# A change to a kernel

A Trainium2 kernel in raw Bass. Each change is traced through the code before it is run; then its result is given, and at the end why.

## The inputs

From the reference program:

~~~python
kernel_name = 'mk_vit_tower_cls_d1_tok_img768_r4_b27b77'
~~~

The reference program's inputs, by name, type and shape:

~~~text
x: float32 [64, 3, 224, 224]
cls_tok: float32 [1, 1, 192]
L0_tok_W_proj: float32 [192, 768]
L0_tok_b_proj: float32 [192]
L0_attn_wq: float32 [4, 192, 192]
L0_attn_wk: float32 [4, 192, 192]
L0_attn_wv: float32 [4, 192, 192]
L0_attn_wo: float32 [4, 192, 192]
L0_attn_w_gate: float32 [192, 768]
L0_attn_w_up: float32 [192, 768]
L0_ffn_gate_w: float32 [192, 4]
L0_ffn_gate_b: float32 [4]
L0_ffn_gate_center: float32 [4]
L0_ffn_w1: float32 [4, 192, 768]
L0_ffn_b1: float32 [4, 768]
L0_ffn_w2: float32 [4, 768, 192]
L0_ffn_b2: float32 [4, 192]
~~~

## The kernel

This version passes the check below. Parts that the changes do not touch are left out, as marked.

~~~python
from contextlib import ExitStack
import concourse.bass as bass
from concourse import mybir
F32 = mybir.dt.float32
F16 = mybir.dt.float16
U32 = mybir.dt.uint32
I32 = mybir.dt.int32
ALU = mybir.AluOpType
ACT = mybir.ActivationFunctionType
AX_X = mybir.AxisListType.X
IMGS = 64
PAIR = 2
STEPS = IMGS // PAIR
TOK = 197
TP = PAIR * TOK
D = 192
KB = 96
DB = D // KB
PATCH = 768
PKT = PATCH // 128
Z_BLOCKS = ((0, 128), (128, D - 128))
E = 4
HD = 16
G = E * D // KB
HG = KB // HD
HU = HG // 2
HP = HG // 2
QKP = E * D // 128
OB = E * D // 128
TERMS = ((0, 0), (1, 0), (1, 1), (2, 1), (3, 2), (4, 2), (4, 3), (5, 3))
KS, QS = 3, 2
VW = 2 * HD + 1
WIN = 64
# ... lines 34 to 47 stand in the diff
MASK_ID = 16384.0
LN_EPS = 1e-5
TOKENS = IMGS * TOK
# ... lines 51 to 54 left out
CAP = TOKENS + TS
# ... lines 56 to 60 left out
TPP = TP + 128 - ROWS[1]
W1N, W2N = 2 * 2 * HID, 2 * HM * D
WREC = W1N + W2N
def tile_of(tt):
# ... lines 65 to 71 stand in the diff
              masks, before, ids0, fill, table, out):
    rec_d = nc.dram_tensor("rec_d", (REC_ROWS, REC), F32, kind="Internal").ap()
    wx_d = nc.dram_tensor("wx_d", (E, 128, WREC), F16, kind="Internal").ap()
    bx_d = nc.dram_tensor("bx_d", (E, 2, D), F16, kind="Internal").ap()
    with ExitStack() as ctx:
        def sb(name, shape, dt=F32):
            return ctx.enter_context(nc.sbuf_tensor(name, shape, dt))
        attention = ExitStack()
        def sb1(name, shape, dt=F32):
            return attention.enter_context(nc.sbuf_tensor(name, shape, dt))
        def sem(name):
            return ctx.enter_context(nc.semaphore(name))
        ident_s = sb("ident_s", [128, 128])
# ... lines 85 to 89 left out
        wqkv_s = sb1("wqkv_s", [128, 2, 3, 2, E * D], F16)
        wgu_s = sb1("wgu_s", [128, 2, OB, 2 * D], F16)
        w1_s = sb1("w1_s", [128, 2, 2, E, HID], F16)
        w2_s = sb1("w2_s", [128, 2, E, HM, D], F16)
        gate_s = sb1("gate_s", [128, 2, 2, E], F16)
        b2_s = sb1("b2_s", [E, 2, D], F16)
        tok_bias_s = sb1("tok_bias_s", [128, 2, D])
# ... lines 97 to 103 stand in the diff
        z = sb1("z", [128, 4, D])
        rec = sb1("rec", [128, 4, REC])
        h, z2 = rec[:, :, 0:D], rec[:, :, D:IDC]
        rec_id = rec[:].bitcast(U32)[:, :, IDC]
        zt1 = sb1("zt1", [128, 3, TP], F16)
        zt2 = sb1("zt2", [128, 3, TPP], F16)
# ... lines 110 to 114 left out
        qt_f = sb1("qt_f", [128, 2 * QKP * TP], F16)
        kt_f = sb1("kt_f", [128, max(2 * QKP * TP, 2 * G * 2 * D)], F16)
        stacks_f = sb1("stacks_f", [128, (KS * HG + QS * HP) * TP], F16)
        v_f = sb1("v_f", [128, PAIR * 3 * E * 12 * VW], F16)
        qt = qt_f[:].rearrange("p (g s t) -> p g s t", s=2, g=QKP)
        kt = kt_f[:, 0:2 * QKP * TP].rearrange("p (g s t) -> p g s t", s=2, g=QKP)
        kst = stacks_f[:, 0:KS * HG * TP].rearrange("p (b h t) -> p b h t", b=KS, h=HG)
# ... lines 122 to 139 stand in the diff
        o_e = w2_s[:].rearrange("p s e m d -> p (s e m d)").bitcast(F32)[:, 0:2 * 4 * 2 * D].rearrange(
            "p (b t d) -> p b t d", b=2, t=4)
        lg = sb1("lg", [128, 4, E])
        top = sb1("top", [128, 4, 1])
        onehot = sb1("onehot", [128, 4, E], F16)
# ... lines 145 to 151 left out
        x_raw = sb1("x_raw", [128, PKT, TP])[:]
        bank = [ctx.enter_context(nc.psum_tensor(f"bank{n}", [128, 512], F32)) for n in range(8)]
        const_in = sem("const_in")
        stage_in = sem("stage_in")
        x_in = sem("x_in")
        y_out = sem("y_out")
        split_hi = sem("split_hi")
        split_lo = sem("split_lo")
        merge_mm = sem("merge_mm")
# ... lines 161 to 167 stand in the diff
        nums = sorted(s.num for s in S.values())
        assert nums == list(range(nums[0], nums[0] + len(nums)))
        per_turn = range(nums[0], nums[-1] + 1)
# ... lines 171 to 193 left out
        def product(psum, passes):
            for n, (stat, mov) in enumerate(passes):
                mm = nc.tensor.matmul(psum, stat, mov, start=(n == 0), stop=(n == len(passes) - 1))
            return mm
        PATCH_BANK, PATCH_PARTS = 7, 6
# ... lines 199 to 205 stand in the diff
            return bank[PROJ_BANK[n]][:, 0:2 * D if proj[n][0] == "v" else TP]
        def proj_target(n, part):
            kind, j = proj[n]
            if kind == "v":
                half, img, _, _ = tile_of(j // 2)
                return v[:, img, 2 * half, 24 * (j % 2):24 * (j % 2) + 24, part * HD:part * HD + HD]
            return (kt if kind == "k" else qt)[:, j, part, :]
# ... lines 213 to 217 left out
        def project_in(pe, n):
            kind, j = proj[n]
            if kind == "v":
                _, _, c0, _ = tile_of(j // 2)
# ... lines 222 to 228 left out
            product(proj_psum(n), passes).then_inc(S["proj_mm"], 1)
        def project_hi(act, n, first=0):
            act.wait_ge(S["proj_mm"], n - first + 1)
            nc.scalar.activation(proj_target(n, 0), proj_src(n), ACT.Copy, scale=proj_scale(n)
                                 ).then_inc(S["proj_hi"], 1)
        def project_lo(dve, n, first=0):
            dve.wait_ge(S["proj_hi"], n - first + 1)
            nc.vector.scalar_tensor_tensor(out=proj_target(n, 1), in0=proj_src(n), scalar=proj_scale(n),
                                           in1=proj_target(n, 0), op0=ALU.mult, op1=ALU.subtract
                                           ).then_inc(S["proj_lo"], 1)
        def stack_queries(sp, g, done):
            j0, p = place_of(g)
            for b in range(3):
                sp.dma_start(qst[32 * b:32 * b + 32, g % QS], qt[32 * p:32 * p + 32, j0:j0 + HP, (0, 0, 1)[b]]
                             ).then_inc(S[done], 16)
        def stack_keys(sp, g, done):
            j0, p = place_of(g)
            for b in range(3):
                for a in range(2):
                    r0, k0 = 32 * b + HD * a, 32 * p + HD * a
                    sp.dma_start(kst[r0:r0 + HD, g % KS, a:HG:2], kt[k0:k0 + HD, j0:j0 + HP, (0, 1, 0)[b]]
                                 ).then_inc(S[done], 16)
        def patch_part(pe, n):
            tt, part = divmod(n, PATCH_PARTS)
            _, _, c0, rows = tile_of(tt)
# ... lines 254 to 258 left out
            for p in range(size * part, size * part + size):
                mm = nc.tensor.matmul(patch_psum(tt), *passes[p], start=(p == 0), stop=(p == len(passes) - 1))
            if part == PATCH_PARTS - 1:
                mm.then_inc(S["patch_mm"], 1)
        def turn(pe, z, ready, b, blk, done):
            f0, fn = Z_BLOCKS[blk]
            for tt in range(4):
                _, _, c0, rows = tile_of(tt)
                if blk == 0:
                    pe.wait_ge(S[ready], tt + 1)
                mm = nc.tensor.transpose(bank[b][0:fn, c0:c0 + rows], z[0:rows, tt, f0:f0 + fn],
                                         ident_s[0:rows, 0:rows])
            mm.then_inc(S[done], 1)
        def high_of(act, b, blk, target, done, his):
            fn = Z_BLOCKS[blk][1]
            act.wait_ge(S[done], blk + 1)
            nc.scalar.copy(target[0:fn, 2 * blk, 0:TP], bank[b][0:fn, 0:TP]).then_inc(S[his], 1)
# ... lines 276 to 288 left out
        def moments(chain, src, tt):
            half, img, _, rows = tile_of(tt)
# ... lines 291 to 301 left out
        def normalise(dve, times, src, z, ready, tt):
            half, _, _, rows = tile_of(tt)
# ... lines 304 to 312 left out
        def logits(b):
            for tt in range(4):
                c0 = tile_of(tt)[2]
                mm = product(bank[b][:, E * tt:E * tt + E],
# ... lines 317 to 371 left out
        with nc.Block() as block:
            @block.sync
            def _(sp):
# ... lines 375 to 401 left out
            def _(act):
# ... lines 403 to 413 left out
            def _(dve):
                for n, (stage, c0, cols, rows, _, target, scale, _) in enumerate(splits):
                    dve.wait_ge(split_hi, n + 1)
                    nc.vector.scalar_tensor_tensor(out=target(1), in0=stage[0:rows, c0:c0 + cols],
                                                   scalar=scale, in1=target(0), op0=ALU.mult,
                                                   op1=ALU.subtract).then_inc(split_lo, 1)
                for g in range(OB):
                    dve.wait_ge(split_hi, len(splits) + g + 1)
                    nc.vector.scalar_tensor_tensor(out=wgu_s[:, 1, g, :], in0=bank[g][:, 0:2 * D],
                                                   scalar=WSCALE, in1=wgu_s[:, 0, g, :], op0=ALU.mult,
                                                   op1=ALU.subtract).then_inc(split_lo, 1)
                dve.wait_ge(split_hi, len(splits) + OB + 1)
                nc.vector.tensor_tensor(x_s[:, 1], x_raw, x_s[:, 0], ALU.subtract).then_inc(split_lo, 1)
# ... lines 427 to 432 left out
            def _(pe):
                pe.wait_ge(const_in, 16 * 2)
                for g in range(OB):
                    parts = [(m, e, k) for m, (b, e) in enumerate(TERMS) if b == g for k in range(DB)]
                    for n, (m, e, k) in enumerate(parts):
                        mm = nc.tensor.matmul(bank[g][:, 0:2 * D], wo_raw[:, k, m, :], wgu_raw[:, e * DB + k, :],
                                              start=(n == 0), stop=(n == len(parts) - 1))
                    mm.then_inc(merge_mm, 1)
        with nc.Block() as block:
            @block.sync
            def _(sp):
                sp.dma_start(x_raw, x_t[1]).then_inc(x_in, 16)
                sp.wait_ge(wx_out, 16 * (3 * E + 2))
                sp.wait_ge(S["dve_zeroed"], 1)
                sp.wait_ge(S["proj_lo"], 2 * HP)
                stack_queries(sp, 0, "stacked_next")
                stack_keys(sp, 0, "stacked_next")
                sp.wait_ge(S["stacked_next"], 16 * 9)
            @block.tensor
            def _(pe):
# ... lines 453 to 457 left out
                for n in range(NV, len(proj)):
                    before = [m for m in range(NV, n) if PROJ_BANK[m] == PROJ_BANK[n]]
                    if before:
                        pe.wait_ge(S["proj_lo"], before[-1] - NV + 1)
                    project_in(pe, n)
            @block.scalar
            def _(act):
# ... lines 465 to 468 left out
                act.wait_ge(x_in, 32)
# ... lines 470 to 472 left out
            def _(pool):
                inverse_std(pool, 0)
            @block.vector
            def _(dve):
                nc.vector.memset(stacks_f[:], 0.0).then_inc(S["dve_zeroed"], 1)
# ... lines 478 to 487 left out
                    low_of(dve, 4 + blk, blk, zt1, "z1t_hi", "z1t_lo")
                for n in range(NV, len(proj)):
                    project_lo(dve, n, NV)
# ... lines 491 to 500 stand in the diff
        SR, TR = 3, 3
        T_BANK, O_BANK, OT_BANK = SR, SR + TR, 7
        GU_BANKS = [u % SR for u in range(UNITS - SR, UNITS)] + [T_BANK] * (SR == 3)
# ... lines 504 to 520 stand in the diff
        Z2_MOMENTS, Z2_NORMS = {1: 0, 2: 1, 3: 2, 4: 3}, {6: (0, 1), 7: (2, 3)}
# ... lines 522 to 537 stand in the diff
            if 0 <= n < half:
                return range(n, n + PATCH_RATE)
            n -= PATCH_RATE * PATCH_GAP
            return range(n, n + PATCH_RATE) if half <= n < 2 * half else ()
        def ot_bank(e, blk):
            return bank[O_BANK if (e, blk) == (1, 1) else OT_BANK]
        with nc.Fori(0, STEPS, hint_back_edge=True) as i:
            with nc.Block(no_gpsimd_drain=True) as block:
                @block.sync
# ... lines 547 to 566 stand in the diff
                    stack_keys(sp, 0, "stacked_next")
                    sp.wait_ge(S["stacked_next"], 16 * 9)
# ... lines 569 to 635 stand in the diff
                        for tt in range(4):
                            _, _, c0, rows = tile_of(tt)
                            mm = nc.tensor.transpose(ot_bank(e, blk)[:, c0:c0 + rows],
                                                     o_e[0:rows, e, tt, 128 * blk:128 * blk + 128],
                                                     ident_s[0:rows, 0:rows])
                        mm.then_inc(S["ot_mm"], 1)
                    def gate_up(tt, b):
                        _, _, c0, rows = tile_of(tt)
                        for s, zi in ((0, 0), (0, 1), (1, 0)):
                            mm = nc.tensor.matmul(bank[GU_BANKS[tt]][0:rows, 0:2 * D], ot[:, b, zi, c0:c0 + rows],
# ... lines 646 to 648 left out
                    def gate_first(tt):
                        if tt == 0:
                            pe.wait_ge(S["ot_lo"], 3)
                        if tt < SR:
                            pe.wait_ge(S["p_ready"], UNITS - SR + tt + 1)
                        else:
                            pe.wait_ge(S["pt_lo"], UNITS)
                        for b in range(OB // 2):
                            gate_up(tt, b)
                    def project_next(n):
                        before = [m for m in range(NV, n) if PROJ_BANK[m] == PROJ_BANK[n]]
                        if n == NV:
                            pe.wait_ge(S["z1t_lo"], 2)
                        if before:
                            pe.wait_ge(S["proj_lo"], before[-1] + 1)
# ... lines 664 to 670 stand in the diff
                            scores(s)
                        for n in V_STEPS.get(s, ()):
                            before = [m for m in range(n) if PROJ_BANK[m] == PROJ_BANK[n]]
                            if before:
                                pe.wait_ge(S["proj_lo"], before[-1] + 1)
                            project_in(pe, n)
                        if s in Z2_TURNS:
                            if Z2_TURNS[s] == 0:
                                pe.wait_ge(S["proj_lo"], NV)
# ... lines 680 to 687 left out
                        for n in patch_at(s):
                            if n == 0:
                                pe.wait_ge(S["pos_read"], 1)
                                pe.wait_ge(S["x_lo"], 1)
# ... lines 692 to 721 left out
                    for tt in range(4):
                        for b in range(OB // 2, OB):
                            if tt == 0:
                                pe.wait_ge(S["ot_lo"], b + 1)
                            mm = gate_up(tt, b)
                        mm.then_inc(S["gu_mm"], 1)
# ... lines 728 to 732 left out
                def _(act):
                    def ot_high(e, blk):
                        act.wait_ge(S["ot_mm"], 3 * e + blk + 1)
                        nc.scalar.copy(ot[:, 3 * e + blk, 0, :], ot_bank(e, blk)[:, 0:TP]).then_inc(S["ot_hi"], 1)
                    def squash(tt):
                        rows = tile_of(tt)[3]
                        act.wait_ge(S["gu_mm"], tt + 1)
                        nc.scalar.activation(sig[0:rows, tt, :], bank[GU_BANKS[tt]][0:rows, 0:D], ACT.Tanh,
                                             scale=0.5 * INV).then_inc(S["sig_ready"], 1)
# ... lines 742 to 760 stand in the diff
                            ins.then_inc(S["p_ready"], 1)
                        for n in V_STEPS.get(s, ()):
                            project_hi(act, n)
                        if s - OT_HI in Z2_TURNS:
                            high_of(act, OT_BANK, Z2_TURNS[s - OT_HI], zt2, "z2t_mm", "z2t_hi")
                        if s - OT_HI in OT_STEPS:
# ... lines 767 to 769 left out
                    def cast_x(k):
                        if k == 0:
                            act.wait_ge(S["patch_mm"], 4)
                            act.wait_ge(x_in, 16 * i + 48)
                        nc.scalar.copy(x_s[:, 0, k], x_raw[:, k])
                    for g in range(G - 3, G):
                        act.wait_ge(S[f"stacked{g % 3}"], stacks_done(g))
# ... lines 777 to 790 left out
                def _(pool):
                    def divide(w):
# ... lines 793 to 796 left out
                        pool.wait_ge(S["o_copied"], w + 1)
                        nc.gpsimd.tensor_tensor(mine, o_raw[0:rows, w % 2, :, :, 0:HD],
                                                o_raw[0:rows, w % 2, :, :, HD:2 * HD],
                                                ALU.add).then_inc(S["o_summed"], 1)
                        pool.wait_ge(S["o_summed"], w + 1)
                        pool.wait_ge(S["o_rcp_ready"], w + 1)
# ... lines 803 to 815 stand in the diff
                @block.vector
                def _(dve):
# ... lines 818 to 824 stand in the diff
                    def invert_o(w):
                        rows = ROWS[w % 2]
                        dve.wait_ge(S["o_copied"], w + 1)
# ... lines 828 to 831 left out
                    def ot_low(e, blk):
                        dve.wait_ge(S["ot_hi"], 3 * e + blk + 1)
                        nc.vector.tensor_tensor(ot[:, 3 * e + blk, 1, :], ot_bank(e, blk)[:, 0:TP],
                                                ot[:, 3 * e + blk, 0, :], ALU.subtract).then_inc(S["ot_lo"], 1)
# ... lines 836 to 847 left out
                        nc.vector.tensor_tensor(h[0:rows, tt, :], h_in[0:rows, tt, :], gu, ALU.add)
                    for s in range(UNITS + LAG_LO):
                        w = window_at(s, LAG_OC)
# ... lines 851 to 879 stand in the diff
                        if s in Z2_MOMENTS:
                            moments(chain, h, Z2_MOMENTS[s])
                        for tt in Z2_NORMS.get(s, ()):
# ... lines 883 to 893 left out
                        done = [n for n in patch_at(s - PATCH_LAG) if (n + 1) % (2 * PATCH_PARTS) == 0]
# ... lines 895 to 924 left out
        with nc.Block() as block:
            @block.sync
            def _(sp):
                sp.wait_ge(wx_out, 16 * (3 * E + 2))
            @block.tensor
            def _(pe):
# ... lines 931 to 936 left out
            def _(act):
                act.wait_ge(x_in, 16 * (STEPS + 2))
# ... lines 939 to 941 left out
            def _(pool):
                inverse_std(pool, 0)
                scatter(pool)
                pool.wait_ge(scat, 64 * (STEPS + 1))
            @block.vector
            def _(dve):
# ... lines 948 to 1008 left out
        Z_BANK, H_BANK, HB, F_BANK = 0, 2, 3, 5
        def w1_of(j, s, blk, m):
            c0 = (2 * s + blk) * HID + 128 * m
            return wx_t[:, j % WS, c0:c0 + 128]
        def w2_of(j, s, m):
            c0 = W1N + (HM * s + m) * D
# ... lines 1015 to 1017 left out
        with nc.Block() as block:
            @block.sync
            def _(sp):
# ... lines 1021 to 1026 left out
                for j in range(NT):
                    r, w = j % RS, j % WS
                    row = sp.value_load(plan_i[0:1, j:j + 1], min_val=0, max_val=E * CAP)
# ... lines 1030 to 1043 left out
            def _(pe):
                def turn_tile(j):
# ... lines 1046 to 1048 left out
                    for blk in range(2):
                        for k in range(TK):
                            f0, fn = Z_BLOCKS[blk]
                            mm = nc.tensor.transpose(bank[Z_BANK + blk][0:fn, 128 * k:128 * k + 128],
# ... lines 1053 to 1085 left out
            def _(act):
# ... lines 1087 to 1105 left out
            def _(pool):
# ... lines 1107 to 1117 left out
            def _(dve):
                def zt_low(j):
                    dve.wait_ge(T["zt_hi"], 2 * j + 1)
                    nc.vector.tensor_tensor(zt_t[:, j % ZS, 1, :], bank[Z_BANK][:, 0:TS], zt_t[:, j % ZS, 0, :],
                                            ALU.subtract).then_inc(T["zt_lo"], 1)
                    dve.wait_ge(T["zt_hi"], 2 * j + 2)
                    nc.vector.tensor_tensor(zt_t[64:128, j % ZS, 2, :], bank[Z_BANK + 1][0:64, 0:TS],
                                            zt_t[0:64, j % ZS, 2, :], ALU.subtract).then_inc(T["zt_lo"], 1)
# ... lines 1126 to 1135 left out
                for j in range(NT):
                    for m in range(HM):
# ... lines 1138 to 1143 left out
                        nc.vector.tensor_tensor(ht[:, j % 2, 1, m, :], gel[:, a % GS, :], ht[:, j % 2, 0, m, :],
                                                ALU.subtract).then_inc(T["ht_lo"], 1)
# ... lines 1146 to 1150 left out
def layouts(x, cls_tok, L0_tok_W_proj, L0_tok_b_proj, L0_attn_wq, L0_attn_wk, L0_attn_wv, L0_attn_wo,
# ... lines 1152 to 1160 left out
    x_t = np.zeros((STEPS, 128, PKT, PAIR, TOK), f)
# ... lines 1162 to 1169 left out
    for g in range(G):
        j0, row = place_of(g)
        order[j0:j0 + HP, row] = HP * g + np.arange(HP)
    columns = (2 * HD * order.reshape(-1, 1) + np.arange(2 * HD)).reshape(-1)
    wq, wk, wv = (w.transpose(2, 0, 1).reshape(D, E * D) for w in (L0_attn_wq, L0_attn_wk, L0_attn_wv))
    wqkv = np.stack([packed(w) for w in (wq[:, columns], wk[:, columns], wv)], 1)
    wgu = np.concatenate([L0_attn_w_gate.T, L0_attn_w_up.T], 1)
    wo = np.zeros((D, 2 * E, 128), f)
    for m, (b, e) in enumerate(TERMS):
# ... lines 1179 to 1189 stand in the diff
    fill[:, REC:] = CAP * np.arange(E)
    c = np.ascontiguousarray
    return dict(
        x_t=x_t.reshape(STEPS, 128, PKT, TP),
# ... lines 1194 to 1206 left out
        masks=np.concatenate(masks, 1).astype(np.float16),
        before=np.stack([np.triu(np.ones((128, 128)), 1), np.ones((128, 128))], 1).astype(np.float16),
# ... lines 1209 to 1225 left out
~~~

## The check

Each version is built for the chip and then run in the instruction-level simulator with its race detector on. The run must end, and the outputs must be finite and agree with the reference within bounds. A version can fail by a data race, a semaphore race, a deadlock, NaN or inf, wrong values, a read of memory that it has not written, or a refusal by the build. The simulator fills memory that was never written with NaN and refuses most reads of bytes that still belong to an earlier tile.

## Change 1, to the kernel above

~~~diff
--- before.py
+++ after.py
@@ -34,14 +34,18 @@
 HID = 768
 HM = HID // 128
 ROWS = (128, TOK - 128)
-QW = (0, 128)
-EDGE = 4
-KW0 = (0, TOK - 128 - EDGE)
-KWN = (128, 128 + EDGE)
-EDGE_STEP = EDGE
-PTN = (HU * 128, HU * (TOK - 128) + EDGE)
-PT2 = (HU + 1) * (TOK - 128)
-UNITS = G * 8
+REST = TOK - 3 * WIN
+UQ = (0, 128 + REST, 128)
+UK = (0, TOK - 128, 129 - WIN)
+UKN = (128, 128, 128 + REST - UK[2])
+RM = 65
+UROWS = (128, 128, RM)
+UHEADS = (HU, HU, 1)
+LATE = WIN + REST
+RQ = HG * PAIR
+ZQ = 3 * WIN + REST + WIN
+PER = 7
+UNITS = G * PER
 WSCALE = 256.0
 INV = 1.0 / WSCALE
 MASKED = 61440.0
@@ -65,7 +69,8 @@
     half, img = tt // 2, tt % 2
     return half, img, TOK * img + 128 * half, ROWS[half]
 def unit_of(u):
-    return u // 8, u // 4 % 2, u // 2 % 2, u % 2
+    g, r = divmod(u, PER)
+    return g, 0 if r < 4 else 1 if r < 6 else 2, r // 2 % 2, r % 2
 def place_of(g):
     return HP * (g // 4), g % 4
 def vit_layer(nc, x_t, wp, tok_bias, wqkv, wo, wgu, gate_w, gate_bc, w1, b1, w2, b2, ident, mask_id,
@@ -97,7 +102,7 @@
         gate_bc_s = sb1("gate_bc_s", [128, 2, E])
         rank_s = sb1("rank_s", [128, E])
         mask_id_s = sb1("mask_id_s", [128, 128], F16)
-        masks_s = sb1("masks_s", [128, HU * sum(KWN)], F16)
+        masks_s = sb1("masks_s", [128, sum(h * n for h, n in zip(UHEADS, UKN))], F16)
         x_s = sb1("x_s", [128, 2, PKT, TP], F16)
         h_next = sb1("h_next", [128, 4, D])
         h_in = sb1("h_in", [128, 4, D])
@@ -122,18 +127,19 @@
         qst = stacks_f[:, KS * HG * TP:].rearrange("p (b h t) -> p b h t", b=QS, h=HP)
         v = v_f[:].rearrange("p (i n h c) -> p i n h c", i=PAIR, n=3, h=E * 12)
         XR, PR = 3, 4
-        OT_AT = PR * 2 * PT2 + XR * 256
-        p_s = sb1("p_s", [128, XR * HU * KWN[1]])
+        p_s = sb1("p_s", [128, XR * HU * 128])
         sig = p_s[:, 0:4 * D].rearrange("p (t d) -> p t d", t=4)
         smin = sb1("smin", [128, XR, HU])
-        pt_f = sb1("pt_f", [128, PR * 2 * HU * KWN[1]], F16)
+        pt_f = sb1("pt_f", [128, PR * 2 * HU * 128], F16)
         pt = pt_f[:].rearrange("p (r s n) -> p r s n", r=PR, s=2)
-        pt_late = w1_s[:].rearrange("p s b e n -> p (s b e n)")[:, 0:PR * 2 * PT2].rearrange(
-            "p (r s n) -> p r s n", r=PR, s=2)
-        edges = w1_s[:].rearrange("p s b e n -> p (s b e n)")[:, PR * 2 * PT2:PR * 2 * PT2 + XR * 256].bitcast(
-            F32).rearrange("p (r n) -> p r n", r=XR)
-        ot = w1_s[:].rearrange("p s b e n -> p (s b e n)")[:, OT_AT:OT_AT + 2 * OB * TP].rearrange(
-            "p (b c t) -> p b c t", b=OB, c=2)
+        freed = w1_s[:].rearrange("p s b e n -> p (s b e n)")
+        freed2 = w2_s[:].rearrange("p s e m d -> p (s e m d)")
+        PL_N, OT_N, QZ_N, RT_N = PR * 2 * HG * LATE, 2 * OB * TP, QS * HP * PAIR * ZQ, 2 * RQ * LATE
+        pt_late = freed[:, 0:PL_N].rearrange("p (r s h q) -> p r s h q", r=PR, s=2, h=HG)
+        ot = freed[:, PL_N:PL_N + OT_N].rearrange("p (b c t) -> p b c t", b=OB, c=2)
+        q_zeros = freed[:, PL_N + OT_N:PL_N + OT_N + QZ_N].rearrange("p (b h i n) -> p b h i n", b=QS, h=HP, i=PAIR)
+        OE_N = 2 * 2 * 4 * 2 * D
+        pt_rest = freed2[:, OE_N:OE_N + RT_N].rearrange("p (s h q) -> p s h q", s=2, h=RQ)
         gated = pt_f[:, 0:8 * D].bitcast(F32).rearrange("p (t d) -> p t d", t=4)
         o_raw = sb1("o_raw", [128, 2, PAIR, HG, VW])
         o_rcp = sb1("o_rcp", [128, 2, PAIR, HG, 1])
@@ -161,7 +167,7 @@
         scat = sem("scat")
         wx_out = sem("wx_out")
         names = """patch_mm embedded z1_ready z2_ready z1t_mm z1t_hi z1t_lo z2t_mm z2t_hi z2t_lo var_ready rstd_ready
-            dve_zeroed proj_mm proj_hi proj_lo v_dup stacked_next stacked0 stacked1 stacked2 scores_mm min_ready p_ready edge_ready pt_mm pt_hi pt_lo pv_mm
+            dve_zeroed proj_mm proj_hi proj_lo v_dup0 v_dup1 q_spread stacked_next stacked0 stacked1 stacked2 scores_mm min_ready p_ready pt_mm pt_hi pt_lo pv_mm
             o_copied o_summed o_rcp_ready o_ready ot_mm ot_hi ot_lo gu_mm sig_ready dve_own h_moved
             tail_ready lg_mm lg_read onehot_ready pos_mm pos_read pos_ready x_lo""".split()
         S = {n: sem(n) for n in names}
@@ -199,7 +205,7 @@
         def patch_psum(tt):
             return bank[PATCH_BANK][0:tile_of(tt)[3], D * (tt % 2):D * (tt % 2) + D]
         qk = [(kind, j) for j in range(QKP) for kind in ("k", "q")]
-        proj = [("v", j) for j in (0, 2, 1, 3, 4, 6, 5, 7)] + qk
+        proj = [("v", j) for j in (0, 2, 4, 6, 1, 3, 5, 7)] + qk
         NV = 8
         PROJ_BANK = [3, 4, 5, 6, 7, 6, 7, 7] + [4, 5, 4, 5, 4, 5, 6, 4, 5, 6, 4, 5]
         def proj_psum(n):
@@ -491,10 +497,10 @@
                 nc.vector.memset(zt2[:], 0.0)
                 nc.vector.memset(rec[:], 0.0)
                 nc.vector.memset(early[:], FAR)
-                nc.vector.memset(v[:, :, 1], 0.0)
                 dve.wait_ge(wx_out, 16 * (3 * E + 2))
                 nc.vector.memset(pt_late, 0.0)
-                nc.vector.memset(edges, 0.0)
+                nc.vector.memset(q_zeros, 0.0)
+                nc.vector.memset(pt_rest, 0.0)
         nc.all_engine_barrier(sems_to_clear=per_turn)
         def stacks_done(g):
             return 16 * sum(9 if m > 0 else 0 for m in range(g % 3, g + 1, 3))
@@ -504,17 +510,24 @@
         def o_bank(rows):
             return bank[O_BANK][0:rows, 0:PAIR * HG * VW].rearrange("p (i h c) -> p i h c", i=PAIR, h=HG)
         def p_slot(u):
-            c0 = u % XR * HU * KWN[1]
-            return p_s[0:ROWS[unit_of(u)[1]], c0:c0 + HU * KWN[unit_of(u)[1]]]
+            kind = unit_of(u)[1]
+            c0 = u % XR * HU * 128
+            return p_s[0:UROWS[kind], c0:c0 + UHEADS[kind] * UKN[kind]]
+        def turned_probs(u):
+            kind, t = unit_of(u)[1], bank[T_BANK + u % TR]
+            if kind == 0:
+                return t[:, 0:HU * 128]
+            if kind == 1:
+                return t[:, 0:HG * WIN].rearrange("p (h q) -> p h q", h=HG)
+            return t[0:UKN[2], 0:RQ * REST].rearrange("p (h q) -> p h q", h=RQ)
         def probs(u, hl):
-            return pt_late[:, u % PR, hl] if unit_of(u)[1] else pt[:, u % PR, hl, 0:PTN[0]]
-        def turned_probs(u):
-            return bank[T_BANK + u % TR][:, 0:PTN[unit_of(u)[1]]]
-        def edge_of(u):
-            return u // 8 * 4 + u % 4
-        def split_heads(ap):
-            return ap.rearrange("p (h k) -> p h k", h=HU)
-        LAG_EDGE, LAG_T, LAG_HI, LAG_LO, LAG_PV = 1, 2, 3, 4, 5
+            kind = unit_of(u)[1]
+            if kind == 0:
+                return pt[:, u % PR, hl]
+            return pt_late[:, u % PR, hl, :, REST:LATE] if kind == 1 else pt_rest[0:UKN[2], hl, :, 0:REST]
+        def split_heads(ap, kind):
+            return ap.rearrange("p (h k) -> p h k", h=UHEADS[kind])
+        LAG_T, LAG_HI, LAG_LO, LAG_PV = 2, 3, 4, 5
         LAG_OC, LAG_OR = 6, 7
         LAG_V = 1
         V_STEPS = {0: (0, 1), 1: (2, 3), 2: (4,), 3: (5,), 4: (6,), 6: (7,)}
@@ -522,16 +535,18 @@
         Z2_TURNS = {9: 0, 12: 1}
         AT_LOGITS, AT_WEIGH, AT_CHOOSE, AT_COUNT, AT_PLACE, AT_RANK = 15, 16, 17, 19, 20, 21
         PATCH_STEP, PATCH_GAP, PATCH_LAG, PATCH_RATE = 22, 2, 1, 2
-        OT_STEPS = {41: 0, 44: 1, 47: 2}
+        OT_STEPS = {38: 0, 41: 1, 44: 2}
         OT_HI, OT_LO = 1, 2
-        Z1_MOMENTS, Z1_NORMS, Z1_TURNS = {40: 0, 42: 1, 44: 2, 46: 3}, {49: (0, 1), 50: (2, 3)}, {52: 0, 56: 1}
-        GU_STEPS = {65: 0}
+        Z1_MOMENTS, Z1_NORMS, Z1_TURNS = {37: 0, 39: 1, 41: 2, 43: 3}, {46: (0, 1), 47: (2, 3)}, {48: 0, 52: 1}
+        GU_STEPS = {57: 0}
         GATE_PROJ = (range(NV + 3, NV + 4), range(NV + 4, NV + 6), range(NV + 6, NV + 7), range(NV + 7, NV + 8))
         GATE_CAST = (range(0, 1), range(1, 3), range(3, 4), range(4, 6))
         PIPE = UNITS + LAG_PV
         def window_at(s, lag):
             u = s - lag
-            return u // 4 if 0 <= u < UNITS and u % 4 == 3 else None
+            return {3: 2 * (u // PER), 6: 2 * (u // PER) + 1}.get(u % PER) if 0 <= u < UNITS else None
+        def window_end(w):
+            return PER * (w // 2) + (PER if w % 2 else 4)
         def patch_at(s):
             half = 2 * PATCH_PARTS
             n = PATCH_RATE * (s - PATCH_STEP)
@@ -547,20 +562,26 @@
                 def _(sp):
                     stack_queries(sp, 1, "stacked1")
                     stack_keys(sp, 1, "stacked1")
+                    def copy_values(part):
+                        heads, done = slice(24 * part, 24 * part + 24), S[f"v_dup{part}"]
+                        k0, n0 = UK[2], 128 - UK[2]
+                        sp.dma_start(v[0:n0, :, 1, heads], v[k0:128, :, 0, heads]).then_inc(done, 16)
+                        sp.dma_start(v[n0:UKN[2], :, 1, heads], v[128 - UK[1]:128 - UK[1] + REST, :, 2, heads]
+                                     ).then_inc(done, 16)
                     sp.wait_ge(S["proj_lo"], 4)
-                    for j in range(HU):
-                        for img in range(PAIR):
-                            sp.dma_start(v[EDGE_STEP * j:EDGE_STEP * j + EDGE, img, 1, j::HU],
-                                         v[KW0[1]:KW0[1] + EDGE, img, 0, j::HU]).then_inc(S["v_dup"], 16)
+                    copy_values(0)
                     stack_keys(sp, 2, "stacked2")
-                    sp.wait_ge(S["x_lo"], 1)
-                    sp.dma_start(x_raw, x_t[(i + 2) % STEPS]).then_inc(x_in, 16)
+                    sp.wait_ge(S["proj_lo"], NV)
+                    copy_values(1)
                     for g in range(2, G):
-                        sp.wait_ge(S["scores_mm"], 8 * (g - QS + 1))
+                        sp.wait_ge(S["scores_mm"], PER * (g - QS + 1))
                         stack_queries(sp, g, f"stacked{g % 3}")
                         if g + 1 < G:
-                            sp.wait_ge(S["scores_mm"], 8 * (g + 1 - KS + 1))
+                            sp.wait_ge(S["scores_mm"], PER * (g + 1 - KS + 1))
                             stack_keys(sp, g + 1, f"stacked{(g + 1) % 3}")
+                        if g == 3:
+                            sp.wait_ge(S["x_lo"], 1)
+                            sp.dma_start(x_raw, x_t[(i + 2) % STEPS]).then_inc(x_in, 16)
                     sp.wait_ge(S["proj_lo"], NV + 2 * HP)
                     sp.wait_ge(S["scores_mm"], UNITS)
                     stack_queries(sp, 0, "stacked_next")
@@ -569,67 +590,83 @@
                 @block.tensor
                 def _(pe):
                     def scores(u):
-                        g, half, hh, img = unit_of(u)
-                        q0, rows = TOK * img + QW[half], ROWS[half]
-                        k0, kn = TOK * img + KW0[half], KWN[half]
-                        if u % 8 == 0 and g > 0:
+                        g, kind, hh, img = unit_of(u)
+                        rows, n = UROWS[kind], UHEADS[kind] * UKN[kind]
+                        if u % PER == 0 and g > 0:
                             pe.wait_ge(S[f"stacked{g % 3}"], stacks_done(g))
+                        if u % PER == 4:
+                            pe.wait_ge(S["q_spread"], 2 * g + 2)
                         if u >= SR:
                             pe.wait_ge(S["p_ready"], u - SR + 1)
-                        ps = bank[u % SR][0:rows, 0:HU * kn]
-                        m0 = half * HU * KWN[0]
-                        nc.tensor.matmul(ps, mask_id_s[:, 0:rows], masks_s[:, m0:m0 + HU * kn],
-                                         start=True, stop=False)
-                        for two, j0, j1 in ((0, 0, 2), (1, 2, 3)) if hh == 0 else ((1, 0, 1), (2, 1, 3)):
-                            h0 = HU * hh
-                            mm = nc.tensor.matmul(ps[:, j0 * kn:j1 * kn], qst[:, g % QS, two, q0:q0 + rows],
-                                                  kst[:, g % KS, h0 + j0:h0 + j1, k0:k0 + kn],
-                                                  start=False, stop=(j1 == HU))
+                        ps = bank[u % SR][0:rows, 0:n]
+                        m0 = sum(UHEADS[k] * UKN[k] for k in range(kind))
+                        nc.tensor.matmul(ps, mask_id_s[:, 0:rows], masks_s[:, m0:m0 + n], start=True, stop=False)
+                        if kind == 2:
+                            for c in range(RQ):
+                                h, img = divmod(c, PAIR)
+                                k0, z0 = TOK * img + UK[2], 3 * WIN - REST * c
+                                mm = nc.tensor.matmul(ps, q_zeros[:, g % QS, h // 2, img, z0:z0 + RM],
+                                                      kst[:, g % KS, h, k0:k0 + UKN[2]],
+                                                      start=False, stop=(c == RQ - 1))
+                        else:
+                            q0, k0 = TOK * img + UQ[kind], TOK * img + UK[kind]
+                            for half in ((hh,), (0, 1))[kind]:
+                                for two, j0, j1 in ((0, 0, 2), (1, 2, 3)) if half == 0 else ((1, 0, 1), (2, 1, 3)):
+                                    h0 = HU * half
+                                    queries = (qst[:, g % QS, two, q0:q0 + 128] if kind == 0 else
+                                               q_zeros[:, g % QS, two, img, (1 - half) * WIN:(1 - half) * WIN + 128])
+                                    mm = nc.tensor.matmul(ps[:, j0 * 128:j1 * 128], queries,
+                                                          kst[:, g % KS, h0 + j0:h0 + j1, k0:k0 + 128],
+                                                          start=False, stop=(j1 == HU and half == (hh, 1)[kind]))
                         mm.then_inc(S["scores_mm"], 1)
                     def turn_p(u):
-                        _, half, _, _ = unit_of(u)
-                        rows, kn = ROWS[half], KWN[half]
+                        kind = unit_of(u)[1]
+                        rows, kn = UROWS[kind], UKN[kind]
                         turned = bank[T_BANK + u % TR]
                         pe.wait_ge(S["p_ready"], u + 1)
                         if u >= TR:
                             pe.wait_ge(S["pt_lo"], u - TR + 1)
                         else:
                             pe.wait_ge(S["proj_lo"], PROJ_BANK.index(T_BANK + u) + 1)
-                        if half:
-                            pe.wait_ge(S["edge_ready"], edge_of(u) + 1)
-                            nc.tensor.transpose(turned[:, HU * rows:HU * rows + rows], edges[0:rows, u % XR],
-                                                ident_s[0:rows, 0:rows])
-                        for j in range(HU):
-                            k0 = j * kn + kn - 128
-                            mm = nc.tensor.transpose(turned[:, j * rows:j * rows + rows],
-                                                     p_slot(u)[:, k0:k0 + 128], ident_s[0:rows, 0:rows])
+                        for j in range(UHEADS[kind]):
+                            mm = nc.tensor.transpose(turned[0:kn, j * rows:j * rows + rows],
+                                                     p_slot(u)[:, j * kn:j * kn + kn], ident_s[0:rows, 0:rows])
                         mm.then_inc(S["pt_mm"], 1)
                     def times_v(u):
-                        g, half, hh, img = unit_of(u)
-                        w = u // 4
-                        rows = ROWS[half]
+                        g, kind, hh, img = unit_of(u)
                         pe.wait_ge(S["pt_lo"], u + 1)
                         if u == 0:
                             pe.wait_ge(S["proj_lo"], 6)
                         if u == UNITS // 2:
                             pe.wait_ge(S["proj_lo"], NV)
-                        if u == 4:
-                            pe.wait_ge(S["v_dup"], 16 * PAIR * HU)
-                        if u % 4 == 0 and w >= 1:
-                            pe.wait_ge(S["o_copied"], w)
-                        h0 = HG * g + HU * hh
-                        o = o_bank(rows)[:, img, HU * hh:HU * hh + HU, :]
-                        if half:
-                            nc.tensor.matmul(o, probs(u, 0)[:, HU * rows:PT2], v[:, img, 1, h0:h0 + HU, :],
-                                             start=True, stop=False)
-                        for j in range(HU):
-                            for hl in range(2):
-                                mm = nc.tensor.matmul(o[:, j], probs(u, hl)[:, j * rows:j * rows + rows],
-                                                      v[:, img, 2 * half, h0 + j, :],
-                                                      start=(hl == 0 and not half), stop=(hl == 1 and not half))
-                        if half:
-                            mm = nc.tensor.matmul(o, probs(u, 1)[:, HU * rows:PT2], v[:, img, 1, h0:h0 + HU, :],
-                                                  start=False, stop=True)
+                        if kind == 2:
+                            pe.wait_ge(S[f"v_dup{g // 4}"], 32)
+                        if u % PER in (0, 4):
+                            w = 2 * g + (u % PER == 4)
+                            if w >= 1:
+                                pe.wait_ge(S["o_copied"], w)
+                        if kind == 0:
+                            o = o_bank(128)[:, img]
+                            for j in range(HU):
+                                h = HU * hh + j
+                                for hl in range(2):
+                                    mm = nc.tensor.matmul(o[:, h], probs(u, hl)[:, j * 128:j * 128 + 128],
+                                                          v[:, img, 0, HG * g + h, :], start=(hl == 0), stop=(hl == 1))
+                        elif kind == 1:
+                            o = o_bank(LATE)[:, img]
+                            for m in range(HG):
+                                h = HU * (m % 2) + m // 2
+                                for hl in range(2):
+                                    mm = nc.tensor.matmul(o[:, h], pt_late[:, u % PR, hl, m], v[:, img, 2, HG * g + h, :],
+                                                          start=(hl == 0), stop=(hl == 1))
+                        else:
+                            for c in range(RQ):
+                                h, img = divmod(c, PAIR)
+                                o = o_bank(LATE)[:, img]
+                                for hl in range(2):
+                                    mm = nc.tensor.matmul(o[:, h], pt_rest[0:UKN[2], hl, c],
+                                                          v[0:UKN[2], img, 1, HG * g + h, :], start=False, stop=(hl == 1),
+                                                          skip_group_check=True)
                         mm.then_inc(S["pv_mm"], 1)
                     def turn_o(e, blk):
                         pe.wait_ge(S["o_ready"], G * e + G)
@@ -664,7 +701,7 @@
                         elif PROJ_BANK[n] == O_BANK:
                             pe.wait_ge(S["ot_lo"], 5)
                         else:
-                            pe.wait_ge(S["pt_lo"], UNITS - (T_BANK + TR - 1 - PROJ_BANK[n]) - 1)
+                            pe.wait_ge(S["pt_lo"], 1 + max(u for u in range(UNITS) if T_BANK + u % TR == PROJ_BANK[n]))
                         project_in(pe, n)
                     for s in range(PIPE):
                         if s < UNITS:
@@ -742,19 +779,17 @@
                     for s in range(UNITS + LAG_HI):
                         u = s - LAG_HI
                         if 0 <= u < UNITS:
-                            half = unit_of(u)[1]
                             act.wait_ge(S["pt_mm"], u + 1)
                             if u >= PR:
                                 act.wait_ge(S["pv_mm"], u - PR + 1)
-                            nc.scalar.copy(probs(u, 0)[:, 0:PTN[half]], turned_probs(u)
-                                           ).then_inc(S["pt_hi"], 1)
+                            nc.scalar.copy(probs(u, 0), turned_probs(u)).then_inc(S["pt_hi"], 1)
                         if s < UNITS:
-                            half = unit_of(s)[1]
-                            rows, kn = ROWS[half], KWN[half]
+                            kind = unit_of(s)[1]
+                            rows, kn = UROWS[kind], UKN[kind]
                             act.wait_ge(S["min_ready"], s + 1)
                             if s >= XR:
                                 act.wait_ge(S["pt_mm"], s - XR + 1)
-                            for j in range(HU):
+                            for j in range(UHEADS[kind]):
                                 ins = nc.scalar.activation(
                                     p_slot(s)[:, j * kn:j * kn + kn], bank[s % SR][0:rows, j * kn:j * kn + kn],
                                     ACT.Exp, scale=-1.0, bias=smin[0:rows, s % XR, j:j + 1])
@@ -803,13 +838,27 @@
                         rcp = o_rcp[0:rows, w % 2]
                         nc.gpsimd.tensor_tensor(mine, mine, rcp.broadcast_to([rows, PAIR, HG, HD]),
                                                 ALU.mult).then_inc(S["o_ready"], 1)
-                    nc.gpsimd.tensor_tensor(x_s[:, 1], x_raw, x_s[:, 0], ALU.subtract).then_inc(S["x_lo"], 1)
+                    def spread_queries(g):
+                        q = qst[0:96, g % QS].rearrange("p h (i t) -> p h i t", i=PAIR)
+                        if g > 0:
+                            pool.wait_ge(S[f"stacked{g % 3}"], stacks_done(g))
+                        if g >= QS:
+                            pool.wait_ge(S["scores_mm"], PER * (g - QS + 1))
+                        nc.gpsimd.tensor_copy(q_zeros[0:96, g % QS, :, :, WIN:2 * WIN], q[:, :, :, UQ[1]:TOK]
+                                              ).then_inc(S["q_spread"], 1)
+                        nc.gpsimd.tensor_copy(q_zeros[0:96, g % QS, :, :, 3 * WIN:3 * WIN + REST],
+                                              q[:, :, :, UQ[2]:UQ[2] + REST]).then_inc(S["q_spread"], 1)
+                    spread_queries(0)
                     inverse_std(pool, 0)
                     nc.gpsimd.tensor_copy(h_in[:, 0:2], h_next[:, 0:2])
                     nc.gpsimd.tensor_copy(h_in[0:ROWS[1], 2:4], h_next[0:ROWS[1], 2:4]).then_inc(S["h_moved"], 1)
+                    spread_queries(1)
+                    nc.gpsimd.tensor_tensor(x_s[:, 1], x_raw, x_s[:, 0], ALU.subtract).then_inc(S["x_lo"], 1)
                     for w in range(2 * G):
                         divide(w)
-                        if w == 2:
+                        if w % 2 == 1 and w // 2 + 2 < G:
+                            spread_queries(w // 2 + 2)
+                        if w == 3:
                             scatter(pool)
                         if w == 9:
                             inverse_std(pool, 1)
@@ -818,7 +867,7 @@
                     chain = Chain(dve)
                     def take_o(w):
                         rows = ROWS[w % 2]
-                        dve.wait_ge(S["pv_mm"], 4 * w + 4)
+                        dve.wait_ge(S["pv_mm"], window_end(w))
                         if w >= 2:
                             dve.wait_ge(S["o_ready"], w - 1)
                         nc.vector.tensor_copy(o_raw[0:rows, w % 2], o_bank(rows)).then_inc(S["o_copied"], 1)
@@ -851,29 +900,19 @@
                         if w is not None:
                             take_o(w)
                         if s < UNITS:
-                            half = unit_of(s)[1]
-                            rows, kn = ROWS[half], KWN[half]
-                            ps = split_heads(bank[s % SR][0:rows, 0:HU * kn])
-                            least = smin[0:rows, s % XR, :]
+                            kind = unit_of(s)[1]
+                            rows, n = UROWS[kind], UHEADS[kind] * UKN[kind]
+                            ps = split_heads(bank[s % SR][0:rows, 0:n], kind)
+                            least = smin[0:rows, s % XR, 0:UHEADS[kind]]
                             dve.wait_ge(S["scores_mm"], s + 1)
                             nc.vector.tensor_reduce(least, ps, AX_X, ALU.min).then_inc(S["min_ready"], 1)
                         for n in V_STEPS.get(s - LAG_V, ()):
                             project_lo(dve, n)
                         u = s - LAG_LO
                         if 0 <= u < UNITS:
-                            half = unit_of(u)[1]
                             dve.wait_ge(S["pt_hi"], u + 1)
-                            nc.vector.tensor_tensor(probs(u, 1)[:, 0:PTN[half]], turned_probs(u),
-                                                    probs(u, 0)[:, 0:PTN[half]], ALU.subtract
+                            nc.vector.tensor_tensor(probs(u, 1), turned_probs(u), probs(u, 0), ALU.subtract
                                                     ).then_inc(S["pt_lo"], 1)
-                        u = s - LAG_EDGE
-                        if 0 <= u < UNITS and unit_of(u)[1]:
-                            dve.wait_ge(S["p_ready"], u + 1)
-                            if u >= XR:
-                                dve.wait_ge(S["pt_mm"], u - XR + 1)
-                            nc.vector.tensor_copy(edges[0:EDGE, u % XR, 0:HU * EDGE],
-                                                  split_heads(p_slot(u)[0:EDGE])[:, :, 0:EDGE]
-                                                  ).then_inc(S["edge_ready"], 1)
                         w = window_at(s, LAG_OR)
                         if w is not None:
                             invert_o(w)
@@ -1179,11 +1218,13 @@
         i0, i1 = max(128 * b, D * e), min(128 * b + 128, D * e + D)
         wo[:, m, i0 - 128 * b:i1 - 128 * b] = L0_attn_wo[e][:, i0 - D * e:i1 - D * e]
     masks = []
-    for half in range(2):
-        q = QW[half] + np.arange(128)[:, None]
-        k = KW0[half] + np.arange(KWN[half])[None, :]
+    row = np.arange(128)[:, None]
+    for q, k0, kn, heads in ((row, UK[0], UKN[0], HU), (UQ[1] + row % WIN, UK[1], UKN[1], HU),
+                             (UQ[2] + row % REST, UK[2], UKN[2], 1)):
+        k = k0 + np.arange(kn)[None, :]
         m = np.where((q - k >= 0) & (q - k < WIN), 0.0, MASKED)
-        masks.append(np.tile(m, (1, HU)))
+        masks.append(np.tile(m, (1, heads)))
+    masks[2][RQ * REST:] = 0.0
     ids0 = np.stack([tile_of(tt)[2] + np.arange(128) for tt in range(4)], 1) - TP
     fill = np.zeros((128, REC + E), f)
     fill[:, IDC] = np.array([FAR_ID], np.uint32).view(f)[0]
~~~

### Trace

1. Hunks in order.
   - Constants: REST=197-192=5, UQ=(0,133,128), UK=(0,69,65), UKN=(128,128,68), UROWS=(128,128,65), UHEADS=(3,3,1), LATE=69, RQ=12, ZQ=192+5+64=261, PER=7, UNITS=16*... with G=4*192/96=8, so UNITS=56.
   - `unit_of`: r 0..3 kind 0, r 4,5 kind 1, r 6 kind 2.
   - Buffers: masks_s, p_s and pt_f narrower; w1_s carries pt_late, ot, q_zeros; w2_s carries pt_rest behind o_e.
   - Semaphores: v_dup0, v_dup1, q_spread added; v_dup and edge_ready removed.
   - `proj` v order, zeroing, schedules, sync stream, scores/turn_p/times_v, exp, Pool spread, DVE take_o and low parts, host masks.

2. Sizes in fp16 elements. w1_s per partition: 2*2*4*768=12288. PL_N=4*2*6*69=3312; OT_N=2*OB*TP with OB=6: 12*394=4728; QZ_N=2*3*2*261=3132 (HP=HG//2, HG=96/16=6, HP=3). The sum is 11172, which fits. w2_s: 2*4*6*192=9216. OE_N=2*2*4*2*192=6144, matching o_e's 3072 fp32; RT_N=2*12*69=1656; the sum 7800 fits. masks_s: 384+384+68=836 against the former 3*(KWN0+KWN1)=3*260=780, small growth; p_s and pt_f shrink.

3. Does anything write q_zeros or pt_rest before w1_s/w2_s are done with their old contents? The zeroing follows `dve.wait_ge(wx_out, 16 * (3 * E + 2))`, as does pt_late's; this covers the DMAs out of the weights. `nc.all_engine_barrier` follows. The gate and expert weights go to wx_d, so the region is free.

4. v part 1. `nc.vector.memset(v[:, :, 1], 0.0)` is removed. New reads are `v[0:UKN[2], img, 1, ...]`, rows 0..67, columns VW=33. Who writes? copy_values: n0=128-65=63; rows 0..62 from tile 0 rows 65..127; rows 63..67 from `v[59:64, :, 2]`, since 128-UK[1]=59. What is tile 2? Tokens 128..196 would sit at rows 0..68 under tile_of, but kind 1 uses keys 69..196 over all 128 partitions, so v tile 2 must hold tokens 69..196: row 59 is token 128. The old KW0[1]=69 reading with 128 main keys used tile 2 with 69+4..., that is, token 197-128-4=65 plus 4 edges and main from 69. So tile 2 already starts at token 69, and row 59..63 are tokens 128..132. Kind 2 keys 65..132 match. The ones columns are copied with the rows.

5. v projection order. New order (0,2,4,6,1,3,5,7). tile_of(j//2): j=0,2 are tt=0,1 (half 0), j=4,6 are tt 2,3, all with part j%2=0. `proj_lo>=4` therefore covers heads 0..23 of all four tiles, and copy_values(0) needs both tile 0 and tile 2. Heads HG*g+h for g<4 are 0..23. `proj_lo>=NV` covers the rest. times_v u==0 waits 6; u==28 waits 8. proj_lo is on DVE in order; proj_hi precedes each. Closed. Does the next iteration's copy collide with reads? Blocks end in barriers.

6. v_dup semaphores: two DMAs each, 32 in all, per-part semaphore; the reader waits 32. Full count, so landed. The DMA moves rows 65:128 of 24 heads, 792 contiguous elements: 63 partitions, image as second dim. Legal.

7. q_zeros layout. Kind 1: queries at [WIN,2WIN) hold tokens 133..196, zeros elsewhere below 192. For half 0, the window starts at 64, columns 64..127 queries and 128..191 zeros: rows 0..63 are queries. For half 1 it starts at 0: rows 64..127. Kind 1 scores for half 0 write heads 0..2 to all 128 rows, zeros for rows 64..127, and half 1 accumulates heads 3..5. So row block a, column j is head 3a+j. Order check: transposing block j gives columns j*128+64*a+q, so m=2j+a; `h = HU * (m % 2) + m // 2` agrees.

8. Kind 2: REST copies at columns 192..196; window z0=192-5c, length 65; rows 5c..5c+4 hold the queries. c=0: 192..256, and 257<=261. c=11: z0=137, ends 201, rows 55..59 are the queries, rows 0..54 are columns 137..191, zeros since queries end at 127. c=0: 197..256 zeros. Rows 60..64 stay zero for c=11: 197..201. Masks for rows from 60 are zero and score zero; exp is finite. The selector `q_zeros[..., h // 2, ...]` must give both head parities: query rows are 32 per group pair, with kst holding key rows `HD*a` for head `a::2`, zero otherwise. qst is [32*b.., HP], so index is h//2, and kst zero rows select. Old code agrees: two=0 covers heads 0,1. Partitions 96..127 of q_zeros stay zero, as stacks_f does.

9. Masks. mask_id times masks, host rows: kind 1 `UQ[1] + row % WIN`; kind 2 `128 + row % 5`, keys 65... . Query 128 needs keys 65..128, query 132 needs 69..132: inside. Kind 1: query 133 needs 70..133, 196 needs 133..196: inside 69..196. The mask matmul for kind 2 uses `masks_s[:, m0:m0+68]`, m0=768, and mask_id columns 0:65.

10. Turned probabilities. Kind 2: out [0:68, 0:65], source [65,68]. turned_probs takes 12*5=60 columns. probs: `pt_rest[0:68, hl, :, 0:5]`; lhsT pt_rest[..., c] is 69 wide with zeros at 5..68. pt_late[..., 5:69] has zeros in 0..4. Kind 1 matmul writes LATE rows 0..68 with start, zeros for rows 0..4; kind 2 then adds start=False rows. Is the accumulation intact? Each kind 1 `start=True` clears the whole bank's bits in three quadrants; the Trainium skill's PSUM page says the bits, not data, and that any matmul sets its columns' bits. For head h: start, then hl=1 adds; the next head's start clears this head's bits in the bank. After all starts, only the last head/img columns retain set bits on real hardware!

11. Test this. Kind 1 u%7=4 (img 0), 5 (img 1) each issue six start=True in O_BANK. The last start is img 1, m=5, h=5. Then kind 2 matmuls with start=False on columns (img 0, h 0) find the bit clear and overwrite: row 5.. results are overwritten by zeros from zero-padded weights, for hl=0; hl=1 adds. Rows 0..4 would be right, rows 5..68 become zero, numerator and denominator both. The zero region is the whole 2 KiB bank by the PSUM page, whichever bytes are written. Does any line preserve the bits? The mask matmul of scores goes to banks 0..2, not O_BANK=6. No re-setting exists. `skip_group_check=True` only removes the group check's complaint.

12. Consequence. For late window heads other than (img 1, h 5), o columns 32 (denominator) are 0+0=0 in rows 5..68. invert_o's left-out lines take a reciprocal of the sum column; 0 gives inf, and 0*inf gives NaN in divide, if the denominator is plain. This hinges on whether the simulator follows bits by bank: the written-bits of PSUM are followed. The old passing code used start=True for edges on o over three heads, then `start=(hl == 0 and not half)` within that span, with closing before the next unit's start: it respected the bank rule, in u order, since each group closes before the next start. The old scores code likewise keeps one start per bank.

13. Remaining sync. spread_queries for g waits stacked and scores_mm 7(g-1); q_spread counts two per g, PE waits 2g+2. Pool g+2 spread after divide of w=2g+1: scores of g+2 units 4.. lie at s=7(g+2)+4, window 2g+1 closes at s=7g+6+5=7g+11, o_copied at 7g+12: seven steps earlier. stack_queries(g+2) over slot g%2 waits scores_mm 7(g+1), but Pool's read of qst for g is also required: q_spread(g) precedes score unit 7g+4, so implied. No cycle. x_raw reload waits x_lo, which Pool issues after spread_queries(1), fed by stacked1 issued first.

14. Weighing. Sizes, masks, layouts and waits close. The one fault standing is certain on every schedule: accumulation across kinds 1 and 2 after later starts cleared the bank's bits. Zero denominators in the late rows are expected to turn into inf or NaN through the reciprocal; should the simulator clear bits only over the written columns, the sums would hold and the version would pass. The forecast is non-finite values from bit clearing, with moderate confidence.

Verdict before the run: it produces NaN or inf (chance of passing: 42 in 100).

### Result

The version produced NaN or inf.

~~~text
NonfiniteError: o_rcp has 11264 nonfinite elements, 85.02415458937197%
~~~

## Trying a fix

Steps 11 and 12 found it. The cut-off rest is not needed: 11264 / 0.8502 gives 13248 = 69 * 192, the `rcp` broadcast of a late window, and 11264 = 64 * 11 * 16: rows 5 to 68, every image-head pair except (img 1, h 5).

~~~diff
--- before.py
+++ after.py
@@ -654,4 +654,8 @@
                                                           v[:, img, 0, HG * g + h, :], start=(hl == 0), stop=(hl == 1))
                         elif kind == 1:
+                            if img == 0:
+                                z0 = PL_N + OT_N + HP * PAIR * ZQ - WIN
+                                nc.tensor.matmul(bank[O_BANK][0:LATE, 0:PAIR * HG * VW], freed[:, z0:z0 + LATE],
+                                                 masks_s[:, 0:PAIR * HG * VW], start=True, stop=False)
                             o = o_bank(LATE)[:, img]
                             for m in range(HG):
@@ -659,5 +663,5 @@
                                 for hl in range(2):
                                     mm = nc.tensor.matmul(o[:, h], pt_late[:, u % PR, hl, m], v[:, img, 2, HG * g + h, :],
-                                                          start=(hl == 0), stop=(hl == 1))
+                                                          start=False, stop=False)
                         else:
                             for c in range(RQ):
@@ -666,6 +670,6 @@
                                 for hl in range(2):
                                     mm = nc.tensor.matmul(o[:, h], pt_rest[0:UKN[2], hl, c],
-                                                          v[0:UKN[2], img, 1, HG * g + h, :], start=False, stop=(hl == 1),
-                                                          skip_group_check=True)
+                                                          v[0:UKN[2], img, 1, HG * g + h, :], start=False,
+                                                          stop=(c == RQ - 1 and hl == 1))
                         mm.then_inc(S["pv_mm"], 1)
                     def turn_o(e, blk):
~~~

One `start=True` matmul now zeroes all 396 columns of the late window and sets their bits; both kinds then add. Its weights are 69 columns of the 128-column zero strip between the two `q_zeros` slots, outside Pool's writes, and `masks_s` is finite. Dropping `skip_group_check=True` brings back the group check, which one open group should satisfy, as in `scores`. The later schedule has not run yet, so a hidden second fault is the main risk. Chance of passing: 73 in 100.

The patched version passed the check.

The pass confirms that the late sums survive once one start opens all 396 columns. That cures the fault and restores the group check that `skip_group_check=True` had bypassed; the patched version was not run on a chip. Each late window gains one matmul and relies on the strip across the boundary of the two `q_zeros` slots (the last 64 columns of the first and the first 64 of the second) staying zero. No hunk was tested alone. The printed `scores` already opens each unit with one start, and the early branch of `times_v` ends each head's group before the next start, so the printed code shows no other place to mend.

## Why change 1 failed

The deciding rule, that a start clears written-bits over the whole bank in each quadrant it touches and that a clear bit makes the next matmul overwrite, is the Trainium skill's PSUM page. Before the change a late unit's one start covered its three heads, an early unit had one per head, and each group ended before the next start. By the same page a chip would lose these sums without an error, so it is harmed (not run).

The trace in hindsight. Steps 10 to 12 decided it and hold. False words: step 1, "masks_s, p_s and pt_f narrower" (`masks_s` grows from 780 to 836 columns, as step 2 itself counts), and its "UNITS=16*..." breaks off (G·PER = 8·7 = 56); step 3, "The gate and expert weights go to wx_d" (`WREC` holds exactly one expert's share of `w1_s` and `w2_s`, 3072 + 2304 elements, so the gate weights have no place in it); step 4, "The old KW0[1]=69" (197-128-4 = 65; 69 is where the 128 main keys begin); step 13, "seven steps earlier" (7g+18 less the 7g+12 of `o_copied` is six; seven counts from the window's close at 7g+11). None bears on the cause.

The result settles step 14's doubt: the simulator clears bits beyond the written columns. Step 12's reciprocal and step 3's weight transfer rested on left-out lines; the counts support the first. The patched version's pass also bears out step 14's words that sizes, masks, layouts and waits close, as far as the check reaches.

To carry over. When a `start=False` matmul is to add onto a partial sum in a PSUM bank, check every `start=True` issued in that bank and quadrant after the partial sum was written, whatever columns it writes.
